# A change to a kernel

A Trainium2 kernel in raw Bass. Each change is traced through the code before it is run; then its result is given, and at the end why.

## The inputs

The reference program's inputs, by name, type and shape:

~~~text
x: float32 [8, 512, 256]
ctx_1024: float32 [8, 512, 256]
mask_SxS2_bk0: bool [512, 512]
L0_xattn_Wq: float32 [256, 256]
L0_xattn_Wk: float32 [256, 256]
L0_xattn_Wv: float32 [256, 256]
L0_xattn_Wo: float32 [256, 256]
L0_xattn_W_bias: float32 [512, 512]
L0_ffn_Ws: float32 [256, 8]
L0_ffn_bs: float32 [8]
L0_ffn_W1: float32 [8, 256, 1024]
L0_ffn_b1: float32 [8, 1024]
L0_ffn_W2: float32 [8, 1024, 256]
L0_ffn_b2: float32 [8, 256]
L1_xattn_Wq: float32 [256, 256]
L1_xattn_Wk: float32 [256, 256]
L1_xattn_Wv: float32 [256, 256]
L1_xattn_Wo: float32 [256, 256]
L1_ffn_Wq: float32 [256, 256]
L1_ffn_bq: float32 [256]
L1_ffn_Wk: float32 [256, 256]
L1_ffn_bk: float32 [256]
L1_ffn_Wv: float32 [256, 256]
L1_ffn_bv: float32 [256]
L1_ffn_Wo: float32 [256, 256]
L1_ffn_bo: float32 [256]
L1_ffn_ln1_g: float32 [256]
L1_ffn_ln1_b: float32 [256]
L1_ffn_ln2_g: float32 [256]
L1_ffn_ln2_b: float32 [256]
L1_ffn_gate_w: float32 [256, 8]
L1_ffn_gate_b: float32 [8]
L1_ffn_W1: float32 [8, 256, 1024]
L1_ffn_b1: float32 [8, 1024]
L1_ffn_W2: float32 [8, 1024, 256]
L1_ffn_b2: float32 [8, 256]
~~~

## The kernel

This version passes the check below. Parts that the changes do not touch are left out, as marked.

~~~python
from collections import namedtuple
from contextlib import ExitStack
from itertools import islice
import concourse.bass as bass
from concourse import mybir
F32 = mybir.dt.float32
BF16 = mybir.dt.bfloat16
U32 = mybir.dt.uint32
U8 = mybir.dt.uint8
ALU = mybir.AluOpType
ACT = mybir.ActivationFunctionType
AX = mybir.AxisListType
P = 128
B, S, D = 8, 512, 256
N = B * S
NC = N // P
CB = S // P
DC = D // P
E, F = 8, 1024
FC = F // P
H, HD = 16, 16
HG = 4
NG = H // HG
# ... lines 24 to 26 left out
TILES_OF = {"L0": 512, "L1": 256}
TILE = TILES_OF["L1"]
# ... lines 29 to 33 left out
SPLIT = 6 * CB
BEGUN = (SPLIT * P * TOPK + E * (TILE - 1)) // TILE
LOOPED = 24
HEAD = 14
# ... lines 38 to 40 left out
WIDE = D + E
def tile_order():
    last, halves = list(range(LOOPED, BEGUN)), list(range(WHOLE, TILES["L1"]))
# ... lines 44 to 47 left out
ORDER = tile_order()
CLOSED = ORDER.index(BEGUN)
SLAB = 16
# ... lines 51 to 54 left out
STEPS = 3
Q_TERMS = (0, 0, 1, 1, 0, 2)
K_TERMS = (0, 1, 0, 1, 2, 0)
KR = 16 * len(Q_TERMS)
def past(n):
    return n + 1
class Stage:
    def __init__(self, nc, ctx, tag):
        self.nc, self.ctx, self.tag, self.sems = nc, ctx, tag, []
    def sb(self, name, shape, dt=F32):
        return self.ctx.enter_context(self.nc.sbuf_tensor(f"{self.tag}_{name}", shape, dt))
    def ps(self, name, shape, dt=F32):
        return self.ctx.enter_context(self.nc.psum_tensor(f"{self.tag}_{name}", shape, dt))
    def sem(self, name):
        self.sems.append(self.ctx.enter_context(self.nc.semaphore(f"{self.tag}_{name}")))
        return self.sems[-1]
    def pool_dma_sem(self, name):
        return self.ctx.enter_context(self.nc.semaphore(f"{self.tag}_{name}"))
    def set_semaphores(self, sp, done=()):
        for s in self.sems:
            if not any(s is d for d in done):
                sp.sem_inc(s, 1)
    def retire(self, sp, earlier):
        for s in earlier:
            sp.sem_clear(s)
def alone(eng):
    eng.nop(nofuse=True)
class Chain:
    def __init__(self, eng, sem, base=0):
        self.eng, self.sem, self.base, self.n = eng, sem, base, 0
# ... lines 85 to 96 left out
class FirstTiles:
    def __init__(self, nc, ctx):
        st = Stage(nc, ctx, "first")
        self.wq, self.wo, self.ws = st.sb("wq", [P, DC, D]), st.sb("wo", [P, DC, D]), st.sb("ws", [P, DC, E])
        self.bs = st.sb("bs", [P, E])
        self.mv, self.rstd = st.sb("mv", [P, NC, 2]), st.sb("rstd", [P, NC])
        self.xn = st.sb("xn", [P, CB, D])
        self.raw = [st.sb(f"mask_raw{i}", [P, CB, S], U8) for i in range(2)]
class KeySource:
    def __init__(self, nc, ctx):
        self.st = st = Stage(nc, ctx, "source")
        self.wk, self.wv = st.sb("wk", [P, DC, D]), st.sb("wv", [P, DC, D])
        self.src = [st.sb(f"src{i}", [P, DC, S]) for i in range(2)]
        self.wk_in, self.wv_in = st.sem("wk_in"), st.sem("wv_in")
        self.src_in = [st.sem(f"src_in{i}") for i in range(2)]
    def load(self, sp, a, b):
        sp.dma_start(self.src[b % 2][:], a["ctxT"].rearrange("(c p) n -> p c n", p=P)[:, :, b * S:(b + 1) * S]
                     ).then_inc(self.src_in[b % 2], 16)
    def load_first(self, sp, a):
        sp.dma_start(self.wk[:], a["L1x_Wk"].rearrange("(c p) n -> p c n", p=P)).then_inc(self.wk_in, 16)
        self.load(sp, a, 0)
        sp.dma_start(self.wv[:], a["L1x_Wv"].rearrange("(c p) n -> p c n", p=P)).then_inc(self.wv_in, 16)
        self.load(sp, a, 1)
def aft_keys(nc, G, a, shared):
    with ExitStack() as ctx:
        st = Stage(nc, ctx, "aft")
# ... lines 123 to 129 left out
        zero = st.sb("zero", [P, D])
# ... lines 131 to 146 left out
        with nc.Block() as block:
            @block.sync
            def _(sp):
                st.set_semaphores(sp)
# ... lines 151 to 161 left out
                sp.dma_start(shared.bs[:], a["L0_bs"].broadcast_to([P, E])).then_inc(later_in, 16)
                sp.wait_ge(zeroed, past(1))
                for dst in (G["rows0"], G["rows1"][:, 0:D], *G["sum0"]):
                    sp.dma_start(dst.rearrange("(c p) d -> p c d", p=P)[:, NC:, :],
                                 zero[:].unsqueeze(1).broadcast_to([P, 1, D])).then_inc(stored, 16)
                sp.dma_start(G["rows1"][:, D:].rearrange("(c p) d -> p c d", p=P)[:, NC:, :],
                             zero[:, 0:E].unsqueeze(1).broadcast_to([P, 1, E])).then_inc(stored, 16)
                sp.wait_ge(x_in, past(16))
                sp.wait_ge(mask_in, past(32))
                sp.wait_ge(later_in, past(64))
                sp.wait_ge(stored, past(64))
            @block.tensor
# ... lines 174 to 308 left out
def aft_tokens(nc, G, a, shared, source):
    with ExitStack() as ctx:
        st = Stage(nc, ctx, "tok")
# ... lines 312 to 327 left out
        X, zero = G["x"], st.sb("zero", [P, D])
# ... lines 329 to 333 left out
        with nc.Block() as block:
# ... lines 335 to 443 left out
            def _(dve):
# ... lines 445 to 482 left out
                    dve.tensor_scalar(G["bias"][i][:], shared.raw[i][:], BIG, -BIG, ALU.mult, ALU.add
                                      ).then_inc(s["spread"], 1)
# ... lines 485 to 492 left out
                shape = [P, NC, E]
# ... lines 494 to 513 left out
class EarlyLists:
    COLS, PARTS, SLABS = CAP // P, 5, NC // SLAB
    def __init__(self, nc, ctx):
        st = Stage(nc, ctx, "early")
        n_all, cols = E * NC, self.COLS
        self.highf, self.lowf = st.sb("highf", [P, n_all]), st.sb("lowf", [P, n_all])
        self.hot_low = [st.sb(f"hot_low{i}", [P, SLAB, P], BF16) for i in range(2)]
        self.hot_high = st.sb("hot_high", [P, SLAB, cols], BF16)
        self.scaled = [st.sb(f"scaled{i}", [P, SLAB, self.PARTS, cols], BF16) for i in range(2)]
        self.chunk_at, self.within = st.sb("chunk_at", [P, NC], BF16), st.sb("within", [P, NC], BF16)
        self.wparts = [st.sb(f"wpart{k}", [P, n_all], BF16) for k in range(3)]
        self.sums, self.total = st.sb("sums", [P, self.PARTS, cols]), st.sb("total", [P, 2, cols])
        self.spare = st.sb("spare", [P, cols])
        TC = TILES_OF["L0"] // P
        self.st, self.KOUT = st, 3 * 16
        self.kparts = [[st.sb(f"k{i}{k}", [P, DC, S], BF16) for k in range(3)] for i in range(2)]
        self.vals = [st.sb(f"vals{i}", [P, CB, VROW]) for i in range(2)]
        self.minus = st.sb("minus", [P, P], BF16)
        self.w1, self.w2 = ([st.sb(f"{n}{i}", shape) for i in range(2)]
                            for n, shape in (("w1", [P, DC, F]), ("w2", [P, FC, D])))
        self.b1, self.b2 = ([st.sb(f"{n}{i}", shape) for i in range(2)] for n, shape in (("b1", [P, FC]), ("b2", [P, D])))
        self.xg = [st.sb(f"xg{i}", [P, TC, D]) for i in range(2)]
        self.get = [st.sb(f"get{i}", [P, TC], U32) for i in range(2)]
        self.w1_in, self.w2_in, self.k_out, self.v_out = (
            [st.sem(f"{n}{i}") for i in range(2)] for n in ("w1_in", "w2_in", "k_out", "v_out"))
        self.get_ready = st.sem("get_ready")
        self.gathered = [st.pool_dma_sem(f"gathered{i}") for i in range(2)]
        self.tables = [(self.chunk_at, True), (self.within, True)] + [(w, False) for w in self.wparts]
    def slab(self, dve, G, chain, built, r, s):
        cols, here = self.COLS, bass.ds(r * NC + s * SLAB, SLAB)
# ... lines 544 to 549 left out
        first = s * SLAB % NC
# ... lines 551 to 560 left out
    def fetch(self, pool, G, e):
        pool.tensor_copy(self.get[e][:], G["row"][:, e * self.COLS:(e + 1) * self.COLS]).then_inc(self.get_ready, 1)
        pool.wait_ge(self.get_ready, past(e + 1))
        for c in range(self.COLS):
            pool.indirect_dma_start(
                out=self.xg[e][:, c, :], out_offset=None, in_=G["rows0"],
                in_offset=bass.IndirectOffsetOnAxis(ap=self.get[e][:, c:c + 1], axis=0)).then_inc(self.gathered[e], 16)
    ENTRY = 5
    def enter(self, dve, G, chain, pt, r):
        cols, here = self.COLS, bass.ds(r * self.COLS, self.COLS)
# ... lines 571 to 574 left out
        chain(dve.scalar_tensor_tensor(out=G["row"][:, here], in0=self.total[:, 0], scalar=-1.0, in1=self.spare[:],
                                       op0=ALU.add, op1=ALU.add))
# ... lines 577 to 582 left out
    def __init__(self, st, early, source, pk, pv, first, end):
        self.early, self.source, self.pk, self.pv, self.first, self.end = early, source, pk, pv, first, end
        self.kv_ps, self.kv_saved, self.framed = (st.sem(n) for n in ("kv_ps", "kv_saved", "framed"))
# ... lines 586 to 588 left out
        source, pk = self.source, self.pk
# ... lines 590 to 604 left out
        source, pv = self.source, self.pv
# ... lines 606 to 630 left out
        early, pk, pv, ps, saved = self.early, self.pk, self.pv, self.kv_ps, self.kv_saved
# ... lines 632 to 661 left out
def expert_choice(nc, G, a, early, source):
    with ExitStack() as ctx:
        st = Stage(nc, ctx, "pick")
# ... lines 665 to 672 left out
        whole, high, low_part = (st.sb(n, [P, E, NC], I32) for n in ("whole", "high", "low_part"))
# ... lines 674 to 681 left out
        entered, copied, masked = (st.sem(n) for n in ("entered", "copied", "masked"))
        framed = kv.framed
        prob = G["weight"][:].rearrange("p (e c) -> p e c", c=NC)
        SLABS, PARTS, GROUPS = early.SLABS, early.PARTS, 4
        INIT, ROUNDS = 2 + STEPS, BITS // 2
        with nc.Block() as block:
# ... lines 688 to 718 left out
                pool.tensor_scalar(back[:], G["before"][:], -1.0, None, ALU.add).then_inc(masked, 1)
# ... lines 720 to 726 left out
            def _(dve):
# ... lines 728 to 738 left out
                        chain(dve.tensor_scalar(G["row"][:], G["spare1"][:].broadcast_to([P, COLS]), -1.0, None, ALU.add))
# ... lines 740 to 755 left out
                shape = [P, STEPS, E]
# ... lines 757 to 813 left out
            def _(pe):
# ... lines 815 to 823 left out
                for i in range(ROUNDS):
                    pe.wait_ge(counted, past(i + 1))
                    width = NC // GROUPS
# ... lines 827 to 848 left out
class Routing:
    COLS = WHOLE * TILE // P + HALVES - HEAD_COLS
    SLABS, PARTS = TOPK * NC // SLAB, 2
    def __init__(self, st):
        tiles, per, cols = TILES["L1"], TOPK * NC, self.COLS
        self.ahead, self.tie = st.sb("ahead", [P, NC, E, E]), st.sb("tie", [P, NC, E, E])
        self.rank, self.chosen, self.at, self.got, self.late = (
            st.sb(n, [P, E, NC]) for n in ("rank", "chosen", "at", "got", "late"))
        self.front, self.scan, self.keep = (st.sb(n, [P, E * NC]) for n in ("front", "scan", "keep"))
        self.full, self.cross = st.sb("full", [P, E, N // TILE]), st.sb("cross", [P, E, E])
        self.steps = st.sb("steps", [P, N // TILE])
        self.size, self.large, self.half, self.turn, self.ended, self.whole = (
            st.sb(n, [P, E]) for n in ("size", "large", "half", "turn", "ended", "whole"))
        self.begun = [st.sb(f"begun{i}", [P, E]) for i in range(4)]
        self.first, self.last, self.jump = ([st.sb(f"{n}{i}", [P, E]) for i in range(3)] for n in ("first", "last", "jump"))
        self.past_end, self.owner, self.again = (st.sb("past_end", [1, tiles, 3 * E]), st.sb("owner", [1, tiles]),
                                                 st.sb("again", [1, tiles]))
        self.place = st.sb("place", [P, per])
        self.place_int, self.high, self.low = (st.sb(n, [P, per], mybir.dt.int32) for n in ("place_int", "high", "low"))
        self.highf, self.lowf = st.sb("highf", [P, per]), st.sb("lowf", [P, per])
        self.place_in = st.sb("place_in", [P, 1])
        self.chunk_at, self.within = st.sb("chunk_at", [P, NC], BF16), st.sb("within", [P, NC], BF16)
        self.hot_low = [st.sb(f"hot_low{i}", [P, SLAB, P], BF16) for i in range(2)]
        self.hot_high = st.sb("hot_high", [P, SLAB, cols], BF16)
        self.scaled = [st.sb(f"scaled{i}", [P, SLAB, self.PARTS, cols], BF16) for i in range(2)]
        self.sums, self.total, self.spare = st.sb("sums", [P, self.PARTS * cols]), st.sb("total", [P, cols]), st.sb("spare", [P, cols])
        counts, self.plist = (st.ps(n, [P, S]) for n in ("counts", "plist"))
        self.pin, self.pall = counts[:, 0:E * NC], counts[:, E * NC:2 * E * NC]
        self.vchain, self.flagged, self.counted, self.owned, self.built, self.summed, self.listed = (
            st.sem(n) for n in ("rvchain", "rflagged", "rcounted", "rowned", "rbuilt", "rsummed", "rlisted"))
# ... lines 879 to 895 left out
    def sizes(self, dve, G, chain):
# ... lines 897 to 900 left out
        total, so_far = scan[:, :, NC - 1], scan[:, :, SPLIT - 1]
# ... lines 902 to 913 left out
    def classes(self, dve, G, chain):
        chain(dve.scalar_tensor_tensor(out=self.whole[:], in0=self.turn[:], scalar=float(HALVES), in1=self.half[:],
                                       op0=ALU.is_lt, op1=ALU.mult))
        chain(dve.tensor_tensor(self.begun[3][:], self.size[:], self.whole[:], ALU.subtract))
        chain(dve.tensor_tensor(self.begun[2][:], self.begun[2][:], self.begun[3][:], ALU.min))
        for k in range(3):
            first, last, mine = self.first[k], self.last[k], self.begun[k + 1]
# ... lines 921 to 932 left out
        chain(dve.scalar_tensor_tensor(out=self.jump[2][:], in0=self.last[2][:], scalar=-float(TILE),
                                       in1=self.jump[2][:], op0=ALU.mult, op1=ALU.add))
# ... lines 935 to 948 left out
        dve.tensor_scalar(G["owner"][:, HEAD:], self.owner[:, HEAD:], float(E - 1), None, ALU.min
                          ).then_inc(self.owned, 1)
    def places(self, dve, G, chain):
        shape = [P, E, NC]
        inside = self.front[:].rearrange("p (e c) -> p e c", c=NC)
        chain(dve.scalar_tensor_tensor(out=self.at[:], in0=to(self.first[0][:], shape, 2), scalar=float(TILE),
                                       in1=inside, op0=ALU.mult, op1=ALU.add))
# ... lines 956 to 974 left out
        here, cols, buf = slice(k * SLAB, (k + 1) * SLAB), self.COLS, k % 2
# ... lines 976 to 993 left out
    def enter(self, dve, G, chain):
# ... lines 995 to 999 left out
        dve.scalar_tensor_tensor(out=G["row"][:, HEAD_COLS:HEAD_COLS + c], in0=self.total[:], scalar=-1.0,
                                 in1=self.spare[:], op0=ALU.add, op1=ALU.add).then_inc(self.listed, 1)
class Opening:
    def __init__(self, nc, ctx):
        self.st = st = Stage(nc, ctx, "open")
        self.stats, self.mv, self.rstd = st.sb("stats", [P, CB, 6]), st.sb("mv", [P, CB, 2]), st.sb("rstd", [P, CB])
        self.xn = st.sb("xn", [P, CB, D])
        self.wqx, self.wox = st.sb("wqx", [P, DC, D]), st.sb("wox", [P, DC, D])
        self.x_in, self.cross_in, self.stats_ready, self.rstd_ready, self.xn_ready, self.chunked, self.summed = (
            st.sem(n) for n in ("x_in", "cross_in", "stats_ready", "rstd_ready", "xn_ready", "chunked", "summed"))
# ... lines 1010 to 1022 left out
    def rows_normed(self, dve, G):
        dve.wait_ge(self.stats_ready, past(1))
# ... lines 1025 to 1031 stand in the diff
    with ExitStack() as ctx:
        st = Stage(nc, ctx, "ex" + tag)
        put, xgT = [st.sb(f"put{i}", [P, TC], U32) for i in range(2)], st.sb("xgT", [P, DC, size])
        if early:
# ... lines 1036 to 1046 stand in the diff
            built, summed, entered, lchain = (st.sem(n) for n in ("built", "summed", "entered", "lchain"))
            LPER = early.SLABS * 2 + early.ENTRY
        shift = st.sb("shift", [P, D]) if tag == "L1" else None
        shift_in = st.sem("shift_in") if tag == "L1" else None
        if out is not None:
# ... lines 1052 to 1054 left out
            gain_in, y_chunked, y_stats, y_chain, y_rstd, y_normed, y_gained, y_ready, stored = (
                st.sem(n) for n in ("gain_in", "y_chunked", "y_stats", "y_chain", "y_rstd", "y_normed", "y_gained",
                                    "y_ready", "stored"))
            y_in = [st.sem(f"y_in{b}") for b in range(B)]
            wt, wt_kept = [st.sb(f"wt{i}", [P, TC]) for i in range(2)], st.sem("wt_kept")
# ... lines 1060 to 1066 left out
        turned, xgT_ready, hid_ps, hid_ready, out_ps, ys_ready, put_ready, biased = (st.sem(n) for n in names)
        added = st.pool_dma_sem("added")
# ... lines 1069 to 1075 left out
        def column(t):
            at = owner_at(t)
# ... lines 1078 to 1092 left out
        def run_lists(eng, tile, first=0):
# ... lines 1094 to 1099 left out
            return t[:, b * CB:(b + 1) * CB, :]
        W1, W2, b1d, b2d = (a[f"{tag}_{n}"] for n in ("W1", "W2", "b1", "b2"))
# ... lines 1102 to 1111 stand in the diff
                    e = t if early else sp.value_load(G["owner"][0:1, bass.ds(owner_at(t), 1)], min_val=0, max_val=E - 1)
                    if not (isinstance(t, int) and t < 2):
                        sp.wait_ge(hid_ready, past((t - 1) * FC))
                        alone(sp)
                    sp.dma_start(w1[slot][:], W1[bass.ds(e, 1)].rearrange("e (c p) f -> p (e c) f", p=P)
                                 ).then_inc(w1_in[slot], 16)
                    sp.dma_start(b1[slot][:], b1d[bass.ds(e, 1)].rearrange("e p c -> p (e c)")).then_inc(w1_in[slot], 16)
                    if not (isinstance(t, int) and t < 2):
                        sp.wait_ge(ys_ready, past(begins(t - 1)))
                        alone(sp)
                    sp.dma_start(w2[slot][:], W2[bass.ds(e, 1)].rearrange("e (c p) d -> p (e c) d", p=P)
                                 ).then_inc(w2_in[slot], 16)
                    sp.dma_start(b2[slot][:], b2d[bass.ds(e, 1), :].broadcast_to([P, D])).then_inc(w2_in[slot], 16)
                if early:
                    opening.st.set_semaphores(sp)
                    run(sp, load, 2)
                    opening.load_weights(sp, a)
                    for b in range(B - LATE, B):
# ... lines 1130 to 1132 left out
                        if b == B - 1:
                            sp.wait_ge(added, begins(tiles) * 16)
                            opening.load_rows(sp, G)
                        kv.store_part(sp, G, b, 2, LO1)
                    for i in range(2):
# ... lines 1138 to 1145 stand in the diff
                    sp.dma_start(gain[:], a["L1_ln2_g"].broadcast_to([P, D])).then_inc(gain_in, 16)
                    def read(b):
                        sp.dma_start(rows_of(Y, b), rows_of(sums[0][0:N, :].rearrange("(c p) d -> p c d", p=P), b)
                                     ).then_inc(y_in[b], 16)
                    def write(b):
                        sp.wait_ge(y_ready, past(b + 1))
                        sp.dma_start(rows_of(out.rearrange("b (c p) d -> p (b c) d", p=P), b), rows_of(X, b)
                                     ).then_inc(stored, 16)
# ... lines 1154 to 1170 left out
                    sp.wait_ge(stored, past(16 * B))
            @block.gpsimd
            def _(pool):
                def fetch(t, slot):
# ... lines 1175 to 1180 stand in the diff
                    for c in range(n):
                        pool.indirect_dma_start(
                            out=xg[slot][:, c, :], out_offset=None, in_=rows,
                            in_offset=bass.IndirectOffsetOnAxis(ap=get[slot][:, c:c + 1], axis=0)
                        ).then_inc(gathered[slot], 16)
                def tile(t, slot, pair, with_list=False):
                    n, begin = chunks(t), begins(t)
                    ahead = early or not isinstance(t, int) or t + 2 < tiles
                    pool.wait_ge(gathered[slot], fetched(t, pair))
                    pool.wait_ge(turned, past(t + 1))
                    alone(pool)
                    if with_list:
                        pool.wait_ge(entered, past(t + 1))
# ... lines 1194 to 1202 left out
                    pool.tensor_copy(put[slot][:, 0:n], G["row"][:, bass.ds(column(t), n)]).then_inc(put_ready, 1)
# ... lines 1204 to 1208 left out
                    for c in range(n):
# ... lines 1210 to 1214 left out
                        pool.indirect_dma_start(
                            out=sums[0], out_offset=bass.IndirectOffsetOnAxis(ap=put[slot][:, c:c + 1], axis=0),
                            in_=ys[slot][:, c, :], in_offset=None, compute_op=ALU.add).then_inc(added, 16)
                chain = None if early else Chain(pool, y_chain)
                def rstds(begin, end):
                    here = slice(begin * CB, end * CB)
# ... lines 1221 to 1223 left out
                    chain(pool.tensor_tensor(yrstd[:, here], yrstd[:, here], G["mhalf"][:, 0:1].broadcast_to([P, n]),
                                             ALU.pow))
# ... lines 1226 to 1234 stand in the diff
                    run_lists(pool, tile, 2)
                else:
                    run(pool, tile, 2)
                if early:
                    for t in (tiles, tiles + 1):
                        pool.wait_ge(gathered[t % 2], fetched(t, None))
                    opening.scale_of(pool, G)
# ... lines 1242 to 1246 left out
            def _(pe):
                def turn_rows(t, slot, pair):
                    pe.wait_ge(gathered[slot], fetched(t, pair))
# ... lines 1250 to 1254 left out
                def tile(t, slot, pair, with_list=False):
                    n, begin = chunks(t), begins(t)
                    pe.wait_ge(w1_in[slot], past((pair + 1) * 32))
# ... lines 1258 to 1324 left out
            def _(dve):
# ... lines 1326 to 1348 left out
                def keep_weights(t, slot):
# ... lines 1350 to 1354 left out
                    dve.tensor_copy(wt[slot][:, 0:n].unsqueeze(2), xg[slot][:, 0:n, bass.ds(e + D, 1)]
                                    ).then_inc(wt_kept, 1)
                def add_shift(here):
                    n = here.stop - here.start
                    dve.tensor_tensor(G["x"][:, here, :], G["x"][:, here, :],
                                      shift[:].unsqueeze(1).broadcast_to([P, n, D]), ALU.add)
                dve.wait_ge(turned, past(1))
# ... lines 1362 to 1370 stand in the diff
                        dve.wait_ge(summed, past(t * early.SLABS))
                        alone(dve)
# ... lines 1373 to 1375 left out
                    early.enter(dve, G, chain, plist, t + FIRST).then_inc(entered, 1)
                    assert chain.n == LPER
                def tile(t, slot, pair, with_list=False):
                    if with_list:
                        list_ahead(t)
                    if not last_one(t):
                        dve.wait_ge(turned, past(t + 2))
                        dve.wait_ge(hid_ps, past(t * FC + FC))
# ... lines 1384 to 1388 left out
                    for c in range(chunks(t)):
                        y = ys[slot][:, c, :]
                        dve.wait_ge(out_ps, past(begin + c + 1))
                        dve.tensor_tensor(y, po[c % 2][:], b2[slot][:], ALU.add).then_inc(biased, 1)
# ... lines 1393 to 1400 left out
                else:
                    rchain = Chain(dve, routing.vchain)
                    routing.compare(dve, G, rchain)
                    def tile_and_rows(t, slot, pair):
# ... lines 1405 to 1417 left out
                            routing.halves_of_places(dve, G, rchain)
                        if isinstance(t, int) and 6 <= t < 6 + routing.SLABS:
# ... lines 1420 to 1425 stand in the diff
                            dve.wait_ge(gain_in, past(16))
# ... lines 1427 to 1442 left out
ROUND = CB * HG
QUADS = ROUND // HG
PROBS = 2 * HG
# ... lines 1446 to 1471 left out
class Where:
    def __init__(self, rows, self_, prev_self, next_self, start=False):
        self.me, self.start = batch_of(rows, self_), start
        self.prev_self, self.next_self = prev_self, next_self
        self.first, self.last = prev_self is None, next_self is None
        self.b = self.me.number
        if not self.first:
            self.prev = batch_of(rows - 1 if prev_self == self_ else B - 1, prev_self)
        if not self.last:
            self.next = batch_of(rows + 1 if next_self == self_ else 0, next_self)
        self.jobs = job_table(prev_self, next_self)
# ... lines 1483 to 1488 left out
        rows, self_, _ = self.me
# ... lines 1490 to 1499 left out
    def at(self, step):
# ... lines 1501 to 1512 left out
class HeadViews:
    def __init__(self, full, parts, xn, xnT, vals, rest):
        def flat(t):
            return t[:].rearrange("p a b -> p (a b)")
        def taken(area, sizes):
            at, out = 0, []
# ... lines 1519 to 1525 left out
        rank, chosen, at, got, keep = taken(flat(xnT), [n] * 5)
        self.rank, self.chosen, self.at, self.got = (v.rearrange("p (e c) -> p e c", c=SPLIT)
                                                     for v in (rank, chosen, at, got))
        self.flags, self.keep = chosen, keep
        scan, front, late, full_, cross, self.closed, self.first, self.last, self.bound, self.jump = taken(
            flat(xn), [n, n, n, E * (N // TILE), E * E, E, E, E, E, E])
# ... lines 1532 to 1539 left out
        self.whole, self.high, self.low = (v.bitcast(I32) for v in (whole, high, low))
        self.past_end = past_end.rearrange("p (t e) -> p t e", e=E)
        self.chunk_at, self.within = chunk_at.bitcast(BF16), within.bitcast(BF16)
        self.hot_low = [parts[x][i][:].rearrange("p a b -> p (a b)").rearrange("p (i l) -> p i l", l=P)
                        for x in "qk" for i in range(3)]
# ... lines 1545 to 1547 left out
        self.scaled = [v[:, m:3 * m].rearrange("p (i k c) -> p i k c", k=2, c=HEAD_COLS) for v in areas]
        self.SLABS = k // HEAD_SLAB
# ... lines 1550 to 1556 stand in the diff
        wk, wv = (st.sb(n, [P, DC, D]) for n in ("wk", "wv"))
# ... lines 1558 to 1564 stand in the diff
        negT = st.sb("negT", [3 * HG, S], BF16)
        prob = [st.sb(f"prob{i}", [P, S]) for i in range(PROBS)]
# ... lines 1567 to 1569 left out
        bias = {n: st.sb(f"b{n}", [P, DC]) for n in "qk"}
        bv, bo = st.sb("bv", [P, DC]), st.sb("bo", [P, D])
        gain, shift = G["place"], G["weight"]
# ... lines 1573 to 1587 left out
        s = {n: st.sem(n) for n in names}
        s.update({"cross_in": opening.cross_in, "stats_ready": opening.stats_ready, "rstd_ready": opening.rstd_ready,
                  "xn_ready": opening.xn_ready, "x_in0": opening.x_in})
        X = G["x"]
        r = HeadViews(full, parts, xn, xnT, vals, {"weights": (wq[False], wq[True], wk, wv, wo[False]), "junk": junk})
        PER = NG * ROUND
# ... lines 1594 to 1610 left out
        def laid_before(of, i):
            whole = of.number * (PER // 2) if not of.self_ else B * (PER // 2)
            return whole + sum(laid(of, k) for k in range(i))
        def first_batch(batch):
            return isinstance(batch.number, int) and batch.number == 0
        with nc.Block() as block:
            @block.sync
            def _(sp):
                def load_x(rows):
                    here = slice(rows * CB, (rows + 1) * CB)
# ... lines 1621 to 1626 stand in the diff
                            assert K_TERMS[begin:begin + n] == tuple(range(first, first + n))
                            sp.dma_start(stack["k"][par][16 * begin:16 * (begin + n), o * HC:(o + 1) * HC, :],
                                         G["kstack"][batch.rows, o, first:first + n].rearrange("k d h s -> (k d) h s")
                                         ).then_inc(s[f"keys_in{o}"], 16)
                def load_values(batch, par):
                    sp.dma_start(vals[par][:], G["values"][bass.ds(batch.rows, 1)].rearrange("b p c w -> p (b c) w")
                                 ).then_inc(s["vals_in"], 16)
                def load_weights():
# ... lines 1635 to 1640 left out
                    for dst, name, width in ((bo, "bo", D), (gb, "gate_b", E), (gain, "ln1_g", D), (shift, "ln1_b", D)):
                        sp.dma_start(dst[:], a[f"L1_{name}"].broadcast_to([P, width])).then_inc(s["loaded"], 16)
# ... lines 1643 to 1650 left out
                def negatives(par, g, index):
                    sp.wait_ge(s["free_d"], past(index + 1))
                    sp.dma_start(stack["q"][par][KR:KR + 3, g * HG:(g + 1) * HG, :], negT[:]).then_inc(s["neg_in"], 16)
                def store_rows(batch):
                    sp.wait_ge(s["u_ready"], past(batch.rows + 1))
                    sp.dma_start(G["rows1"][:, 0:D].rearrange("(c p) d -> p c d", p=P)[:, bass.ds(batch.rows * CB, CB), :],
                                 yn[:]).then_inc(s["rows_stored"], 16)
                def store_prob(rows):
# ... lines 1659 to 1665 stand in the diff
                    load_x(1)
                    fill(w, 0, 0)
                    fill(w, 0, 1)
                    negatives(0, 0, w.index("d", "neg0+"))
                def batch(w, par):
                    if w.next_self is False:
                        sp.wait_ge(s["s_ps"], past(w.b * PER))
# ... lines 1673 to 1683 left out
                    if w.next_self:
                        sp.wait_ge(s["s_ps"], past(w.b * PER))
# ... lines 1686 to 1693 left out
                    if not w.last:
                        fill(w, 1 - par, 1)
# ... lines 1696 to 1705 stand in the diff
                def turn_chunk(bank, rows_, m):
                    for t in range(CB):
# ... lines 1708 to 1721 left out
                def job(of, bank, name, index, piece=None):
# ... lines 1723 to 1727 left out
                    if kind == "turn":
                        pe.wait_ge(s["xn_ready"], past(of.number + 1))
# ... lines 1730 to 1871 left out
            def _(act):
                def job(of, par, name, index):
# ... lines 1874 to 1877 left out
                    elif kind in ("k", "q"):
# ... lines 1879 to 1883 left out
                        if of.self_:
                            ins = act.activation(full[kind][:, i, :], pj["a"][:], ACT.Identity,
                                                 bias=bias[kind][:, i:i + 1])
# ... lines 1887 to 1942 left out
            def _(pool):
# ... lines 1944 to 1955 left out
                def norm(of):
                    pool.wait_ge(s["stats_ready"], past(of.number + 1))
                    norm_rstd(pool, G, chain, mv, rstd).then_inc(s["rstd_ready"], 1)
                def keep(of, par):
                    pool.wait_ge(s["xn_ready"], past(of.number + 1))
# ... lines 1961 to 1965 left out
                    pool.tensor_tensor(ukept[par][:], xn[:], shift[:].unsqueeze(1).broadcast_to([P, CB, D]),
                                       ALU.add).then_inc(s["xn_kept"], 1)
                def clear(i):
                    pool.wait_ge(s["cut1" if i else "xn_ready"], past(1))
                    pool.memset(stack["k"][i][KR:KR + 3, :, :], 1.0).then_inc(s["cleared"], 1)
                    pool.wait_ge(s["cleared"], past(i + 1))
# ... lines 1972 to 1982 stand in the diff
                    pool.tensor_tensor(rr, rr, yn[:], ALU.add).then_inc(s["u_added"], 1)
# ... lines 1984 to 1988 left out
                def batch(w, par):
# ... lines 1990 to 1992 left out
                    if w.prev_self:
                        norm_y(w.prev)
                        add_y(w.prev, 1 - par)
                    if not w.last:
                        cut(w, 1)
                    if w.next_self:
# ... lines 1999 to 2005 stand in the diff
                chain = Chain(dve, s["vchain"])
# ... lines 2007 to 2019 left out
                def apply_chunk(w, t):
                    of = w.next
                    if t == 0:
                        dve.wait_ge(s["rstd_ready"], past(of.number + 1))
                        dve.wait_ge(s["stats_ready"], past(of.number + 1))
# ... lines 2025 to 2039 left out
                        ins = dve.tensor_tensor_reduce(junk[:, i % TOPS, :], pm[i % TOPS][:], G["bias"][0][:, t, :], 1.0,
                                                       -BIG / 2, ALU.add, ALU.max, tops[g % 2][:, t, j:j + 1])
# ... lines 2042 to 2125 left out
                def rank_head(half):
                    here = slice(half * SPLIT // 2, (half + 1) * SPLIT // 2)
                    shape = [P, SPLIT // 2, E, E]
# ... lines 2129 to 2140 left out
                def place_head():
                    n, shape = E * SPLIT, [P, E, SPLIT]
# ... lines 2143 to 2161 left out
                def split_head():
# ... lines 2163 to 2172 left out
                    chain(dve.tensor_scalar(r.place_in, G["spare1"][:], -float(N), None, ALU.add))
                    chain(dve.tensor_scalar(r.chunk_at, G["token1"][:, 0:SPLIT], r.place_in, None, ALU.subtract))
                    chain(dve.tensor_copy(r.within, r.place_in.broadcast_to([P, SPLIT])))
                def owner_head():
# ... lines 2177 to 2183 stand in the diff
                    mine = slice(first, first + HEAD_SLAB)
                    high_ = [P, HEAD_SLAB, HEAD_COLS]
# ... lines 2186 to 2192 left out
                def enter_head():
                    c = HEAD_COLS
                    dve.wait_ge(s["summed"], past(1))
# ... lines 2196 to 2203 stand in the diff
                    for k in range(4):
                        cut_maxima(w.next, 0, None, k)
# ... lines 2206 to 2275 left out
def build(nc, a, out):
    with ExitStack() as ctx:
        def sb(name, shape, dt=F32):
            return ctx.enter_context(nc.sbuf_tensor(name, shape, dt))
        def dram(name, shape, dt=F32):
            return nc.dram_tensor(name, shape, dt, kind="Internal").ap()
        G = {
# ... lines 2283 to 2286 left out
            "bias": [sb(f"bias{i}", [P, CB, S], BF16) for i in range(2)],
            "ratio": sb("ratio", [P, DC, B]), "prob": sb("prob", [P, NC, E]),
            "place": sb("place", [P, E * NC]), "weight": sb("weight", [P, E * NC]),
            "row": sb("row", [P, COLS], U32), "roww": sb("roww", [P, COLS]),
            "owner": sb("owner", [1, TILES["L1"]], mybir.dt.int32),
            "rows0": dram("rows0", [N + P, D]), "rows1": dram("rows1", [N + P, WIDE]),
# ... lines 2293 to 2298 stand in the diff
        source = KeySource(nc, sources)
        with ExitStack() as keep:
            shared = FirstTiles(nc, keep)
            aft_keys(nc, G, a, shared)
            aft_tokens(nc, G, a, shared, source)
        with ExitStack() as keep:
            early = EarlyLists(nc, keep)
# ... lines 2306 to 2314 stand in the diff
    from concourse.bass_utils import run_bass_kernel_spmd
    i = {k: np.asarray(v) for k, v in inputs.items()}
# ... lines 2317 to 2349 left out
~~~

## The check

Each version is built for the chip and then run in the instruction-level simulator with its race detector on. The run must end, and the outputs must be finite and agree with the reference within bounds. A version can fail by a data race, a semaphore race, a deadlock, NaN or inf, wrong values, a read of memory that it has not written, or a refusal by the build. The simulator fills memory that was never written with NaN and refuses most reads of bytes that still belong to an earlier tile.

## Change 1, to the kernel above

~~~diff
--- before.py
+++ after.py
@@ -1025,7 +1025,36 @@
         dve.wait_ge(self.rstd_ready, past(1))
         norm_apply(dve, lambda t: self.xn[:, t, :], lambda t: G["x"][:, t, :], self.mv, self.rstd
                    ).then_inc(self.xn_ready, 1)
-def experts(nc, G, a, tag, gelu, early=None, out=None, opening=None, source=None):
+class HeadTiles:
+    def __init__(self, nc, ctx, G):
+        self.st = st = Stage(nc, ctx, "head")
+        tc = TILE // P
+        self.qstack, self.b1 = st.sb("qstack", [P, H, S], BF16), st.sb("b1", [P, FC])
+        self.get = [st.sb(f"get{i}", [P, tc], U32) for i in range(2)]
+        whole = self.qstack[:].rearrange("p h s -> p (h s)").bitcast(F32)
+        self.w1 = whole[:, 0:DC * F].rearrange("p (c f) -> p c f", c=DC)
+        self.w2 = whole[:, DC * F:DC * F + FC * D].rearrange("p (c d) -> p c d", c=FC)
+        self.xg = [G["bias"][i][:].rearrange("p c s -> p (c s)").bitcast(F32)[:, 0:tc * WIDE].rearrange(
+            "p (c w) -> p c w", c=tc) for i in range(2)]
+        self.w1_in, self.w2_in = ([st.sem(f"{n}{i}") for i in range(2)] for n in ("w1_in", "w2_in"))
+        self.get_ready, self.entered, self.owned, self.prob_stored = (
+            st.sem(n) for n in ("get_ready", "entered", "owned", "prob_stored"))
+        self.gathered = [st.pool_dma_sem(f"gathered{i}") for i in range(2)]
+    def load_first(self, sp, G, a):
+        e = sp.value_load(G["owner"][0:1, ORDER[0]:ORDER[0] + 1], min_val=0, max_val=E - 1)
+        sp.dma_start(self.w1, a["L1_W1"][bass.ds(e, 1)].rearrange("e (c p) f -> p (e c) f", p=P)).then_inc(self.w1_in[0], 16)
+        sp.dma_start(self.b1[:], a["L1_b1"][bass.ds(e, 1)].rearrange("e p c -> p (e c)")).then_inc(self.w1_in[0], 16)
+        sp.dma_start(self.w2, a["L1_W2"][bass.ds(e, 1)].rearrange("e (c p) d -> p (e c) d", p=P)).then_inc(self.w2_in[0], 16)
+    def fetch(self, pool, G, t):
+        n = TILE // P
+        at = ORDER[t] * n
+        pool.tensor_copy(self.get[t][:], G["row"][:, at:at + n]).then_inc(self.get_ready, 1)
+        pool.wait_ge(self.get_ready, past(t + 1))
+        for c in range(n):
+            pool.indirect_dma_start(
+                out=self.xg[t][:, c, :], out_offset=None, in_=G["rows1"],
+                in_offset=bass.IndirectOffsetOnAxis(ap=self.get[t][:, c:c + 1], axis=0)).then_inc(self.gathered[t], 16)
+def experts(nc, G, a, tag, gelu, early=None, out=None, opening=None, source=None, head=None):
     rows, sums, tiles, size = G["rows" + tag[1]], G["sum" + tag[1]], TILES[tag], TILES_OF[tag]
     width = D if early else WIDE
     TC = size // P
@@ -1036,11 +1065,10 @@
             w1, w2, b1, b2, get, xg = early.w1, early.w2, early.b1, early.b2, early.get, early.xg
             w1_in, w2_in, get_ready, gathered = early.w1_in, early.w2_in, early.get_ready, early.gathered
         else:
-            w1, w2 = ([st.sb(f"{n}{i}", shape) for i in range(2)] for n, shape in (("w1", [P, DC, F]), ("w2", [P, FC, D])))
-            b1, b2 = ([st.sb(f"{n}{i}", shape) for i in range(2)] for n, shape in (("b1", [P, FC]), ("b2", [P, D])))
-            get, xg = [st.sb(f"get{i}", [P, TC], U32) for i in range(2)], [st.sb(f"xg{i}", [P, TC, width]) for i in range(2)]
-            w1_in, w2_in = ([st.sem(f"{n}{i}") for i in range(2)] for n in ("w1_in", "w2_in"))
-            get_ready, gathered = st.sem("get_ready"), [st.pool_dma_sem(f"gathered{i}") for i in range(2)]
+            w1, w2 = [head.w1, st.sb("w1", [P, DC, F])], [head.w2, st.sb("w2", [P, FC, D])]
+            b1, b2 = [head.b1, st.sb("b1", [P, FC])], [st.sb(f"b2{i}", [P, D]) for i in range(2)]
+            get, xg = head.get, head.xg
+            w1_in, w2_in, get_ready, gathered = head.w1_in, head.w2_in, head.get_ready, head.gathered
         hid, ys = st.sb("hid", [P, FC, size]), [st.sb(f"ys{i}", [P, TC, D]) for i in range(2)]
         if early:
             plist = st.ps("plist", [P, S])
@@ -1102,10 +1130,7 @@
         with nc.Block() as block:
             @block.sync
             def _(sp):
-                if early:
-                    st.set_semaphores(sp)
-                else:
-                    sp.sem_inc(get_ready, 1)
+                st.set_semaphores(sp)
                 def load(t, slot, pair):
                     if not early and isinstance(t, int) and t == HEAD:
                         sp.wait_ge(routing.owned, past(1))
@@ -1138,8 +1163,8 @@
                         sp.wait_ge(early.k_out[i], past(B // 2 * early.KOUT))
                         sp.wait_ge(early.v_out[i], past(B // 2 * 16))
                 else:
-                    load(0, 0, 0)
-                    st.set_semaphores(sp, (get_ready,))
+                    first = sp.value_load(G["owner"][0:1, ORDER[0]:ORDER[0] + 1], min_val=0, max_val=E - 1)
+                    sp.dma_start(b2[0][:], b2d[bass.ds(first, 1), :].broadcast_to([P, D])).then_inc(w2_in[0], 16)
                     sp.wait_ge(turned, past(1))
                     load(1, 1, 0)
                     sp.dma_start(shift[:], a["L1_ln2_b"].broadcast_to([P, D])).then_inc(shift_in, 16)
@@ -1175,6 +1200,7 @@
                     n = chunks(t)
                     if not early and isinstance(t, int) and t == HEAD:
                         pool.wait_ge(routing.listed, past(1))
+                        pool.wait_ge(head.prob_stored, past(16))
                     pool.tensor_copy(get[slot][:, 0:n], G["row"][:, bass.ds(column(t), n)]).then_inc(get_ready, 1)
                     pool.wait_ge(get_ready, past(t + 1))
                     alone(pool)
@@ -1226,9 +1252,6 @@
                     chain(pool.tensor_tensor(ynbias[:, here], ymv[:, here, 0], yrstd[:, here], ALU.mult))
                     pool.tensor_scalar(ynbias[:, here], ynbias[:, here], -1.0, None, ALU.mult
                                        ).then_inc(y_rstd, end - begin)
-                if not early:
-                    fetch(0, 0)
-                    fetch(1, 1)
                 tile(0, 0, 0, bool(early))
                 tile(1, 1, 0, bool(early))
                 if early:
@@ -1362,9 +1385,6 @@
                 save_turned(TC)
                 if not early:
                     keep_weights(0, 0)
-                if shift:
-                    dve.wait_ge(shift_in, past(16))
-                    add_shift(slice(0, NC // 2))
                 def list_ahead(t):
                     chain = Chain(dve, lchain, t * LPER)
                     for part in range(early.SLABS):
@@ -1420,6 +1440,9 @@
                             routing.slab(dve, G, rchain, t - 6)
                         if isinstance(t, int) and t == 6 + routing.SLABS:
                             routing.enter(dve, G, rchain)
+                        if isinstance(t, int) and t == HEAD - 1:
+                            dve.wait_ge(shift_in, past(16))
+                            add_shift(slice(0, NC // 2))
                         if isinstance(t, int) and t == LOOPED:
                             add_shift(slice(NC // 2, NC))
                         if isinstance(t, int) and t == CLOSED:
@@ -1550,7 +1573,7 @@
         assert self.SLABS == len(self.hot_low) == len(areas)
 def to(t, shape, axis):
     return t.unsqueeze(axis).broadcast_to(shape)
-def attention(nc, G, a, opening):
+def attention(nc, G, a, opening, head):
     with ExitStack() as ctx:
         st = Stage(nc, ctx, "att")
         wq, wo = ({False: first, True: st.sb(n, [P, DC, D])} for n, first in (("wq", opening.wqx), ("wo", opening.wox)))
@@ -1558,7 +1581,8 @@
         stats, mv, rstd, xn, xnT = opening.stats, opening.mv, opening.rstd, opening.xn, st.sb("xnT", [P, DC, S])
         full = {n: st.sb(f"{n}f", [P, DC, S]) for n in "kq"}
         parts = {n: [st.sb(f"{n}{k}", [P, DC, S], BF16) for k in range(3)] for n in "kq"}
-        stack = {n: [st.sb(f"{n}stack{i}", [KR + 3, H, S], BF16) for i in range(2)] for n in "qk"}
+        stack = {"q": [head.qstack, st.sb("qstack1", [KR + 3, H, S], BF16)],
+                 "k": [st.sb(f"kstack{i}", [KR + 3, H, S], BF16) for i in range(2)]}
         vals = [st.sb(f"vals{i}", [P, CB, VROW]) for i in range(2)]
         tops, rest = [st.sb(f"tops{i}", [P, CB, HG]) for i in range(2)], st.sb("rest", [P, CB, HG])
         neg3 = st.sb("neg3", [P, CB, 3, HG], BF16)
@@ -1621,6 +1645,7 @@
                     sp.dma_start(X[:, here, :], G["sum0"][0][0:N, :].rearrange("(c p) d -> p c d", p=P)[:, here, :]
                                  ).then_inc(s[f"x_in{rows % 2}"], 16)
                 st.set_semaphores(sp)
+                head.st.set_semaphores(sp)
                 def load_keys(batch, par):
                     for o in range(DC):
                         for begin, first, n in ((0, 0, 2), (2, 0, 2), (4, 2, 1), (5, 0, 1)):
@@ -1659,7 +1684,8 @@
                     here = slice(rows * CB, (rows + 1) * CB)
                     sp.wait_ge(s["prob_ready"], past(rows + 1))
                     sp.dma_start(G["rows1"][0:N, D:].rearrange("(c p) e -> p c e", p=P)[:, here, :],
-                                 G["prob"][:, here, :]).then_inc(s["prob_stored"], 16)
+                                 G["prob"][:, here, :]
+                                 ).then_inc(head.prob_stored if rows == B - 1 else s["prob_stored"], 16)
                 def before(w):
                     load_keys(w.next, 0)
                     load_values(w.next, 0)
@@ -1696,10 +1722,13 @@
                         negatives(1 - par, 0, w.index("d", "neg0+"))
                 def behind(last, after):
                     store_prob(last.rows - 1)
+                    sp.wait_ge(head.owned, past(1))
+                    sp.wait_ge(s["s_ps"], past(last.number * PER))
+                    head.load_first(sp, G, a)
                     store_rows(last)
+                    sp.wait_ge(s["rows_stored"], past(16 * B))
+                    sp.wait_ge(s["prob_stored"], past(16 * (B - 1)))
                     store_prob(last.rows)
-                    sp.wait_ge(s["rows_stored"], past(16 * B))
-                    sp.wait_ge(s["prob_stored"], past(16 * B))
                 run(sp, before, batch, behind)
             @block.tensor
             def _(pe):
@@ -1972,11 +2001,19 @@
                 def norm_y(of):
                     pool.wait_ge(s["y_stats"], past(of.rows + 1))
                     norm_rstd(pool, G, chain, ymv, yrstd).then_inc(s["y_rstd"], 1)
-                def add_y(of, par):
+                def fetch_head():
+                    pool.wait_ge(head.entered, past(1))
+                    pool.wait_ge(s["rows_stored"], past(16 * SPLIT // CB))
+                    pool.wait_ge(s["prob_stored"], past(16 * SPLIT // CB))
+                    for t in range(2):
+                        head.fetch(pool, G, t)
+                def add_y(of, par, between=None):
                     pool.wait_ge(s["yn_ready"], past(of.rows + 1))
                     alone(pool)
                     chain(pool.tensor_tensor(yn[:], yn[:], gain[:].unsqueeze(1).broadcast_to([P, CB, D]), ALU.mult))
                     pool.tensor_tensor(yn[:], yn[:], ukept[par][:], ALU.add).then_inc(s["u_ready"], 1)
+                    if between:
+                        between()
                     pool.wait_ge(s["u_ready"], past(of.rows + 1))
                     alone(pool)
                     rr = X[:, bass.ds(of.rows * CB, CB), :]
@@ -1999,7 +2036,7 @@
                         keep(w.next, 1 - par)
                 def behind(last, after):
                     norm_y(last)
-                    add_y(last, 1)
+                    add_y(last, 1, fetch_head)
                 run(pool, before, batch, behind)
             @block.vector
             def _(dve):
@@ -2177,7 +2214,8 @@
                     chain(dve.tensor_tensor(r.past_end[0:1], to(r.last[0:1, :], [1, HEAD, E], 1),
                                             to(G["lane"][0:1, 0:HEAD], [1, HEAD, E], 2), ALU.is_le))
                     chain(dve.tensor_reduce(r.owner[0:1], r.past_end[0:1], AX.X, ALU.add))
-                    chain(dve.tensor_scalar(G["owner"][:, 0:HEAD], r.owner[0:1], float(E - 1), None, ALU.min))
+                    dve.tensor_scalar(G["owner"][:, 0:HEAD], r.owner[0:1], float(E - 1), None, ALU.min
+                                      ).then_inc(head.owned, 1)
                 def slab_head(k):
                     here = slice(k * HEAD_SLAB, (k + 1) * HEAD_SLAB)
                     first = k * HEAD_SLAB % SPLIT
@@ -2196,8 +2234,8 @@
                     chain(dve.tensor_copy(r.sums, pm[2][:, 0:2 * c]))
                     chain(dve.tensor_tensor(r.total, r.sums[:, 0:c], r.sums[:, c:2 * c], ALU.add))
                     chain(dve.tensor_scalar(r.spare, r.total, 0.0, G["spare1"][:, 0:1], ALU.is_equal, ALU.mult))
-                    chain(dve.scalar_tensor_tensor(out=G["row"][:, 0:c], in0=r.total, scalar=-1.0, in1=r.spare,
-                                                   op0=ALU.add, op1=ALU.add))
+                    dve.scalar_tensor_tensor(out=G["row"][:, 0:c], in0=r.total, scalar=-1.0, in1=r.spare,
+                                             op0=ALU.add, op1=ALU.add).then_inc(head.entered, 1)
                 def before(w):
                     for n in range(ROUND):
                         max_step(w.next, 0, n)
@@ -2293,6 +2331,7 @@
             "sum0": [dram("sum0", [N + P, D])], "sum1": [dram("sum1", [N + P, D])],
             "kstack": dram("kstack", [B, DC, 3, 16, HC, S], BF16), "values": dram("values", [B, P, CB, VROW]),
         }
+        head = HeadTiles(nc, ctx, G)
         held = ctx.enter_context(ExitStack())
         opening = Opening(nc, held)
         sources = ctx.enter_context(ExitStack())
@@ -2306,9 +2345,9 @@
             expert_choice(nc, G, a, early, source)
             experts(nc, G, a, "L0", ACT.Gelu_apprx_tanh, early, opening=opening, source=source)
         sources.close()
-        attention(nc, G, a, opening)
+        attention(nc, G, a, opening, head)
         held.close()
-        experts(nc, G, a, "L1", ACT.Gelu, out=out)
+        experts(nc, G, a, "L1", ACT.Gelu, out=out, head=head)
 def kernel(**inputs):
     import numpy as np
     import concourse.bacc as bacc
~~~

### Trace

1. The hunks, in order.
- `HeadTiles`: `qstack` [P,H,S] bf16, with `w1`, `w2` as fp32 views of it; `xg` as fp32 views of `G["bias"]`; `b1`, `get`; semaphores `w1_in`, `w2_in`, `get_ready`, `entered`, `owned`, `prob_stored`, `gathered`; `load_first`, `fetch`.
- `experts` L1 takes slot 0 of `w1`, `w2`, `b1` and both `get`, `xg` from `head`.
- SP in `experts`: plain `st.set_semaphores(sp)`; `load(0, 0, 0)` becomes one `b2[0]` load on `w2_in[0]`.
- `fetch` at `t == HEAD` also waits `head.prob_stored`.
- `fetch(0, 0)`, `fetch(1, 1)` leave L1; the first `add_shift` moves to `t == HEAD - 1`.
- `attention`: `stack["q"][0]` is `head.qstack`; `head.st.set_semaphores(sp)`; the last `store_prob` counts on `head.prob_stored`.
- SP `behind`: new waits, `head.load_first`, final waits reordered.
- Pool: `fetch_head` inside `add_y(last, 1, ...)`.
- DVE: `owner_head` and `enter_head` end on `head.owned`, `head.entered` instead of the chain.
- `build`: `HeadTiles` allocated on `ctx`.

2. Shapes. `qstack` holds 16·512·2 = 16384 bytes per partition, 4096 fp32. `w1` takes 0:2048, `w2` 2048:4096, an exact fit. A `bias` tile is 4·512·2 = 4096 bytes, 1024 fp32, and `xg` needs 2·264 = 528. All views keep dim 0 as the partition. The gather moves fp32 `rows1` into an fp32 view, with no cast. `qstack` now has 128 partitions instead of `KR + 3` = 99; the printed use `[KR:KR + 3, ...]` is sliced, and the matmul operands are left out.

3. Does SBUF overflow? `qstack` (16384), `b1` (32) and `get` (2·8) now live from the start, about 16.1 KiB more in the `aft`, `pick` and L0 stages. Attention is flat, since one stack moved; L1 shrinks by the `xg` tiles. `EarlyLists` alone holds 32 KiB of weights, 12 KiB of `kparts` and 8 KiB of `xg`; `KeySource` 12 KiB; `Opening` 8 KiB. `CAP`, `VROW`, `X` and the stage tiles are left out, so the total cannot be formed.

4. Semaphore counts across the two blocks. Head semaphores get +1 once, in attention.
- `w1_in[0]`: 1 + 16 + 16 = 33 = `past((pair + 1) * 32)` at pair 0.
- `w2_in[0]`: 1 + 16 (`w2`) + 16 (`b2[0]` in L1) = 33; both transfers are needed to reach it.
- `get_ready`: 2 and 3 after the two head fetches; `fetch(2)` raises it to 4 = `past(3)`.
- `gathered[t]`: not pre-set, 2·16 = 32 each, the same count that the removed `fetch(0, 0)` gave with `TC` = 2.
- `s["prob_stored"]`: 7 stores, 113 = `past(16 * (B - 1))`; the eighth brings `head.prob_stored` to 17 = `past(16)`.
`get_ready` is no longer in the L1 `st.sems`, so it gets no second +1. The totals agree.

5. Is `qstack` overwritten under the score matmuls? `load_first` follows `sp.wait_ge(s["s_ps"], past(last.number * PER))`, with `PER` = 4·16 = 64. The same form in `batch(w)` stands before refilling stack `1 - par`. The last batch has par 1 (`add_y(last, 1)`), so stack 0 served the batch before it, and the wait covers all its scores. The skill's TensorE page states that matmuls complete in program order, so the count is a sound fence. Writers of `stack["q"][0]` for that batch landed before the scores read them.

6. Is `G["owner"]` ready? `owner_head` increments `head.owned` on its write, and SP waits `past(1)` before `value_load`. Dropping `chain(...)` lowers `chain.n` by one in each place; later chain waits use the counter, provided the left-out lines hold no fixed count.

7. Are the `bias` tiles free when `fetch_head` gathers into them? The reader is `dve.tensor_tensor_reduce(..., G["bias"][0][:, t, :], ...)`, the maxima over the masked scores. Pool reaches `fetch_head` after `pool.wait_ge(s["y_stats"], past(last.rows + 1))` and `s["yn_ready"]`, which follow the last batch's attention output and so its maxima and scores. The readers of `bias[1]` are left out; the same waits lie behind the last batch's work.

8. Are the gathered rows stored, and can these waits be met two ways? `16 * SPLIT // CB` = 16·24/4 = 96, so both waits are for 97, six batches, rows 0 to 3071. The waits stand in `behind`, late. At that point Pool has just issued the add that raises `u_ready` to `past(8)`. Store 7 of rows (batch 6) was released by `add_y(w.prev)` in the last batch, and `store_rows(last)` is released by this very add. `store_prob(last.rows - 1)`, the seventh prob store, is the first line of SP's `behind`. So at least the seventh increments on both semaphores are outside anything that Pool waits for.

9. Following it. The Trainium skill, "DMA: Bandwidth & Descriptors", says that two DMAs in flight on one semaphore can fill a count before the earlier has landed. Value 97 is unambiguous only if SP waits for 97 before issuing the seventh store. For `rows_stored`, `yn` is a single buffer: rewriting it for batch k+1 needs store k finished, and `store_rows` waits `u_ready` after that rewrite, so row stores are serialised and 97 means batches 0 to 5. For `prob_stored`, `G["prob"]` is [P,NC,E] with a slice per batch, so no reuse forces a wait. `store_prob` prints only `sp.wait_ge(s["prob_ready"], ...)`. Stores 6 and 7 share the semaphore with no printed wait between them. The old code's printed wait was the full `past(16 * B)`, which no interleaving can fake. Whether the head routing or `batch` (lines 1673 to 1693) waits on `prob_stored` is left out. On the printed lines, the new wait at 97 can be met by a mix of stores.

10. The gather beside later stores. `in_=G["rows1"]` names the whole tensor, while `store_rows(last)` writes rows 3584 to 4095 unordered with it. The head list holds tokens below 3072 or the spare rows from N up, zeroed in `aft_keys`. The bytes are disjoint; a detector that took the whole pattern would flag it, and the Trainium skill does not say which.

11. Block ends. The last `store_prob` and `load_first` can stay in flight past attention; their consumers, and those of the gathers, wait on `prob_stored`, `w1_in`, `w2_in`, `gathered`. `G["prob"]` and the destinations live on `ctx`. `add_shift` at t = 13 waits `shift_in`, and `X` is written out only after `y_ready`. `put` and `G["row"]` reads follow `head.entered` through Pool's order.

12. Weighing. Counts, shapes and the aliasing of `qstack` and `bias` close on printed waits. A space refusal at build would come first but cannot be shown. The one fault that the printed lines leave open is `pool.wait_ge(s["prob_stored"], past(16 * SPLIT // CB))`, an intermediate value on a semaphore whose stores are not serialised, with the seventh store issued independently. The forecast is a semaphore race there, with the reservation that a left-out wait could close it.

Verdict before the run: it fails with a semaphore race (chance of passing: 40 in 100).

### Result

The version failed with a semaphore race.

~~~text
SemaphoreRace: Pool (I-16665) waits for semaphore $249 att_prob_stored >= 97, which can be met by SP (I-4774) (incremented it to 97) and also by SP (I-4776) (incremented it to 113): on hardware the wait may pass after either.
~~~

## Trying a fix

Steps 8 and 9 found this: Pool's wait for 97 on `att_prob_stored` counts six stores ending at SP I-4774, but the seventh, I-4776, goes out unordered with them. A wait for 97 on SP before `store_prob(last.rows - 1)` supplies the order and keeps the early fetch.

~~~diff
--- before.py
+++ after.py
@@ -1722,4 +1722,5 @@
                         negatives(1 - par, 0, w.index("d", "neg0+"))
                 def behind(last, after):
+                    sp.wait_ge(s["prob_stored"], past(16 * SPLIT // CB))
                     store_prob(last.rows - 1)
                     sp.wait_ge(head.owned, past(1))
~~~

With the seventh store held until SP sees 97, its increments come after the six that Pool counts, so 97 can mean only those. The six are already issued, so no deadlock follows, and no total changes. The remaining risk is hidden behind this fault: the gather names all of `rows1` while later stores write it, and the `bias` lifetimes rest partly on left-out lines. A pass is more likely than not. Chance of passing: 76 in 100.

The patched version passed the check.

The run confirms that ordering the seventh store after the six that Pool counts closes the race; the patched version was not run on a chip. The patch cures the fault. It gives up the overlap of the seventh probability store, and of `head.load_first` behind it, with the earlier ones. Waiting for all seven in `fetch_head` would also do. "The six are already issued" rests partly on left-out calls of `store_prob`.

## Why change 1 failed

The deciding rule, from the Trainium skill, "DMA: Bandwidth & Descriptors": a later DMA on a shared semaphore can fill the count before the earlier one has landed. An increment that a wait does not count is harmless once it is ordered after the wait or after the increments counted. Before the change, the printed wait was for the full `past(16 * B)`.

A chip is exposed too, on a schedule where the sixth store is late: the gather from `G["rows1"]` would read stale probability columns (not run).

The trace in hindsight. The forecast was right, by the real cause; steps 8 and 9 decided it, and the message settles that no left-out wait closes it.

Step 8 is false in "seventh increments on both semaphores are outside anything that Pool waits for" if step 9's `yn` argument holds, since Pool has then passed `yn_ready` for batch 7. That argument rests on left-out lines; the patched version keeps the `rows_stored` wait at 97 and passes. Step 9 is too strict in "only if SP waits for 97 before issuing the seventh store": any order that puts the seventh store's increments after the six counted, or after Pool's wait, would do. Steps 5 to 7 rested on left-out lines too, so step 12 is false in saying that the aliasing of `qstack` and `bias` closes on printed waits. The patched version keeps the allocations and `in_=G["rows1"]`, so the doubts of steps 3 and 10 did not stop it in the simulator.

To carry over. When a change adds a wait on a DMA completion semaphore for less than its final total, list every DMA on that semaphore that the wait does not count, and check that its increments are ordered after the wait or after the increments that the wait counts. A wait for that count on the issuing engine before it issues the next DMA is one way to get this.
